# A change to a kernel

A Trainium2 kernel in raw Bass. Each change is traced through the code before it is run; then its result is given, and at the end why.

## The inputs

From the reference program:

~~~python
kernel_name = 'mk_adaln_d2_jaxref_r8_b4b77e'
~~~

The reference program's inputs, by name, type and shape:

~~~text
L0_attn_x: float32 [4, 1024, 128]
L0_attn_qkv_w: float32 [128, 384]
L0_attn_qkv_b: float32 [384]
L0_attn_out_w: float32 [128, 128]
L0_attn_out_b: float32 [128]
L0_attn_norm1_w: float32 [128]
L0_attn_norm2_w: float32 [128]
L0_attn_mlp_w1: float32 [128, 512]
L0_attn_mlp_b1: float32 [512]
L0_attn_mlp_w2: float32 [512, 128]
L0_attn_mlp_b2: float32 [128]
L0_ffn_router_w: float32 [8, 128]
L0_ffn_router_bias: float32 [8]
L0_ffn_sw1: float32 [128, 256]
L0_ffn_sw3: float32 [128, 256]
L0_ffn_sw2: float32 [256, 128]
L0_ffn_ew1: float32 [8, 128, 128]
L0_ffn_ew2: float32 [8, 128, 128]
L0_c: float32 [4, 128]
L0_wmod: float32 [128, 768]
L1_attn_Wq: float32 [128, 128]
L1_attn_Wk: float32 [128, 128]
L1_attn_Wv: float32 [128, 128]
L1_attn_Wo: float32 [128, 128]
L1_attn_Wg: float32 [128, 128]
L1_attn_bg: float32 [128]
L1_ffn_Wqkv: float32 [6, 128, 3072]
L1_ffn_q_scale: float32 [6, 64]
L1_ffn_k_scale: float32 [6, 64]
L1_ffn_Wo: float32 [6, 1024, 128]
L1_ffn_ln_g: float32 [6, 128]
L1_ffn_ln_b: float32 [6, 128]
L1_ffn_W1: float32 [6, 128, 682]
L1_ffn_b1: float32 [6, 682]
L1_ffn_W2: float32 [6, 341, 128]
L1_ffn_b2: float32 [6, 128]
L1_c: float32 [4, 128]
L1_wmod: float32 [128, 768]
~~~

## The kernel

This version passes the check below. Parts that the changes do not touch are left out, as marked.

~~~python
from contextlib import ExitStack
import concourse.bass as bass
from concourse import mybir
F32 = mybir.dt.float32
BF16 = mybir.dt.bfloat16
ALU = mybir.AluOpType
ACT = mybir.ActivationFunctionType
AX = mybir.AxisListType
ds = bass.ds
P = 128
B, L, C = 4, 1024, 128
N = B * L
TPB = L // P
NT = N // P
GW = 512
NG = N // GW
GPB = L // GW
HEADS = 16
HD = C // HEADS
VW = 32
F_MLP = 4 * C // P
EXPERTS = 8
SHARED = 256 // P
DEPTH = 6
DH = 64
INNER = HEADS * DH
PAIRS = HEADS // 2
WIN = 32
NWIN = P // WIN
KEYS = 2 * WIN
HALO = WIN
DIN = int(C * 4 * 2 / 3)
CH = [(0, 128), (128, 128), (256, DIN - 256)]
# ... lines 34 to 39 stand in the diff
    with ctx:
        def sb(name, shape, dt=F32, scope=ctx):
            return scope.enter_context(nc.sbuf_tensor(name, shape, dt))
        primed = []
        def sem(name):
            return ctx.enter_context(nc.semaphore(name))
        def step(name):
            primed.append(sem(name))
            return primed[-1]
        X = sb("X", [P, N])
        H = sb("H", [P, N])
        XSA = sb("XSA", [P, B * XSW])
        XSF = sb("XSF", [P, B * XSW])
        Wqkv = sb("Wqkv", [P, 3 * INNER])
# ... lines 54 to 60 left out
        ident = sb("ident", [P, P])
# ... lines 62 to 139 left out
        rope = sb("rope", [P, 2, TPB, 2 * DH], scope=late)
        ropel = sb("ropel", [P, 2, TPB, 2 * DH], scope=late)
        wmask = sb("wmask", [P, 2, GW], BF16, scope=late)
        identh = sb("identh", [P, P], BF16, scope=late)
# ... lines 144 to 156 stand in the diff
        pE = sb("pE", [P, INNER], scope=work)
        pT = sb("pT", [P, PAIRS, P], scope=work)
# ... lines 159 to 165 stand in the diff
        fx = sb("fx", [P, 2, GW], scope=ffn)
        gl = sb("gl", [P, 3, GW], scope=ffn)
        hg = sb("hg", [P, 3, GW], scope=ffn)
        ffn.close()
        late.close()
        PS = ctx.enter_context(nc.psum_tensor("PS", [P, 8, GW], F32))
        s_load = sem("s_load")
        s_load2 = sem("s_load2")
        s_wa = sem("s_wa")
        s_wf = sem("s_wf")
        s_out = sem("s_out")
# ... lines 177 to 182 stand in the diff
        n_mean, n_xc, n_sq, n_var = step("n_mean"), step("n_xc"), step("n_sq"), step("n_var")
        n_ve, n_ln, n_r, n_used, n_out = step("n_ve"), step("n_ln"), step("n_r"), step("n_used"), step("n_out")
        a_ht, a_qk, a_qf, a_kf = step("a_ht"), step("a_qk"), step("a_qf"), step("a_kf")
        a_abs, a_exp, a_ln, a_qsp = sem("a_abs"), step("a_exp"), step("a_ln"), step("a_qsp")
# ... lines 187 to 192 left out
        d_y, d_h2, d_x = step("d_y"), step("d_h2"), step("d_x")
        e_lg, e_sg, e_sgt, e_s, e_dve = step("e_lg"), step("e_sg"), step("e_sgt"), step("e_s"), step("e_dve")
        e_comb, e_cT, e_cTs = step("e_comb"), step("e_cT"), step("e_cTs")
        e_u, e_act, e_mul, e_down, e_y, e_x = (step("e_u"), step("e_act"), step("e_mul"), step("e_down"),
# ... lines 197 to 208 stand in the diff
        t_s, t_max, t_sub, t_exp = step("t_s"), step("t_max"), step("t_sub"), step("t_exp")
        t_pT, t_pTc, t_o, t_orec, t_on = (step("t_pT"), step("t_pTc"), step("t_o"), step("t_orec"),
                                          step("t_on"))
        t_oT, t_oTc, t_y, t_h, t_xs = step("t_oT"), step("t_oTc"), step("t_y"), step("t_h"), step("t_xs")
        h_u, h_act, h_hg, h_y, h_h, h_xs = (step("h_u"), step("h_act"), step("h_hg"), step("h_y"),
                                            step("h_h"), step("h_xs"))
        loads = [
# ... lines 216 to 222 left out
            (wr[:, :], a["router_wT"]), (rbias[:, :], a["router_bias"].broadcast_to([P, EXPERTS])),
            (sw1[:, :], a["sw1"]), (sw3[:, :], a["sw3"]), (sw2[:, :, :], a["sw2"]),
# ... lines 225 to 232 stand in the diff
            sp.dma_start(Wqkv[:, :], a["Wqkv"][ds(l, 1), :, :].rearrange("o p n -> (o p) n")).then_inc(s_wa, 16)
            sp.dma_start(Wo6[:, :, :], a["Wo"][ds(l, 1), :, :, :].rearrange("o p c n -> (o p) c n")).then_inc(s_wa, 16)
            sp.dma_start(qks[:, :, :], a["qks"][ds(l, 1), :, :].broadcast_to([P, 2, DH])).then_inc(s_wa, 16)
        def load_ffn(sp, l):
            sp.dma_start(W1[:, :], a["W1"][ds(l, 1), :, :].rearrange("o p n -> (o p) n")).then_inc(s_wf, 16)
            sp.dma_start(W2[:, :, :], a["W2"][ds(l, 1), :, :, :].rearrange("o p c n -> (o p) c n")).then_inc(s_wf, 16)
            sp.dma_start(lncol[:, :], a["lncol"][ds(l, 1), :, :].rearrange("o p n -> (o p) n")).then_inc(s_wf, 16)
            sp.dma_start(b1col[:, :], a["b1col"][ds(l, 1), :, :].rearrange("o p n -> (o p) n")).then_inc(s_wf, 16)
            sp.dma_start(b2col[:, :], a["b2col"][ds(l, 1), :, :].rearrange("o p n -> (o p) n")).then_inc(s_wf, 16)
        def wait_apart(eng, semaphore, value):
            eng.wait_ge(semaphore, value)
            eng.sem_inc(s_apart, 1)
        def end_phase(eng, n):
            eng.drain().then_inc(s_phase, 1)
            wait_apart(eng, s_phase, 4 * n + 4)
# ... lines 248 to 251 left out
        LN_MLP, ST_MLP = NG, 2 * NG
        LN_MOE, ST_MOE = NG, 3 * NG
        LN_PREP1, ST_PREP1 = 2 * NG, 4 * NG
        LN_WO1, ST_WO1 = 3 * NG, 5 * NG
        LN_FFN, ST_FFN = 4 * NG, 6 * NG
        def mean_pe(pe, src, u, bank):
            pe.wait_ge(n_xc, u + 1)
            pe.matmul(PS[:, bank, :], onesm[:, :], src, start=True, stop=True).then_inc(n_mean, 1)
        def centre_dve(dve, src, u, su, bank):
            dve.wait_ge(n_mean, u + 2)
            dve.wait_ge(n_used, su + 1)
            dve.tensor_tensor(xc[:, :], src, PS[:, bank, :], ALU.subtract).then_inc(n_xc, 1)
        def square_act(act, src, su):
            act.wait_ge(n_var, su + 1)
            act.activation(sq[:, :], src, ACT.Square).then_inc(n_sq, 1)
        def var_pe(pe, su, bank):
            pe.wait_ge(n_sq, su + 2)
            pe.wait_ge(n_ve, su + 1)
            pe.matmul(PS[:, bank, :], onesm[:, :], sq[:, :], start=True, stop=True).then_inc(n_var, 1)
        def eps_dve(dve, su, bank, eps):
# ... lines 272 to 278 stand in the diff
            act.wait_ge(n_ln, su + 2)
            act.activation(rs[:, :], rs[:, :], ACT.Exp, scale=-0.5).then_inc(n_r, 1)
        def affine_dve(dve, dst, u, su, scale, shift):
            dve.wait_ge(n_r, su + 2)
            dve.wait_ge(n_out, u + 1)
            dve.tensor_tensor(xn[:, :], xc[:, :], rs[:, :], ALU.mult).then_inc(n_used, 1)
            dve.wait_ge(n_used, su + 2)
            dve.tensor_scalar(dst, xn[:, :], scale, shift, ALU.mult, ALU.add).then_inc(n_out, 1)
# ... lines 287 to 293 left out
        def la_pe(pe, i, n, cosine):
# ... lines 295 to 311 left out
            for q in range(4):
                mm = pe.matmul(PS[:, 2 + q, :], kf[:, :], Qbd[:, 4 * q:4 * q + 4, :].rearrange("p h t -> p (h t)"),
                               start=True, stop=True)
            mm.then_inc(a_s, 1)
# ... lines 316 to 324 left out
            for h in range(HEADS):
                r = VW * (h % 4)
                mm = pe.matmul(PS[r:r + VW, 6, (h // 4) * P:(h // 4 + 1) * P], vaug[:, h, :], Pm[:, h, :],
# ... lines 328 to 331 left out
            for c in range(kinds):
                mm = pe.matmul(PS[:, 0, c * w:(c + 1) * w], ktok[:, c, :], vaug[:, :, 0:HD + 1], start=True, stop=True)
# ... lines 334 to 336 left out
            for q in range(4):
                mm = pe.transpose(PS[:, 7, q * P:(q + 1) * P], oT[:, q, :], ident[:, :])
# ... lines 339 to 371 left out
        def la_dve(dve, i, n, cosine):
# ... lines 373 to 401 left out
            dve.tensor_tensor(Pm[:, :, :], PS[:, 2:6, :].rearrange("p b (h t) -> p (b h) t", t=P),
                              cmask[:, 0 if cosine else 1, :].unsqueeze(1).broadcast_to([P, HEADS, P]),
                              ALU.mult).then_inc(a_pm, 1)
            dve.wait_ge(a_st, n + 2)
            new = stnew[:, 0:kinds, :, :].rearrange("p c h v -> p (c h) v")
            dve.tensor_tensor(new, PS[:, 0, 0:kinds * w].rearrange("p (h v) -> p h v", v=HD + 1),
                              hm9[:, 0:kinds * HEADS, :], ALU.mult).then_inc(a_stm, 1)
            dve.wait_ge(a_stm, n + 2)
            sums = state[:, 0:kinds, :, 0:HD + 1].rearrange("p c h v -> p (c h) v")
            dve.tensor_tensor(sums, sums, new, ALU.add).then_inc(a_state, 1)
            dve.wait_ge(a_ot, n + 2)
            o = PS[:, 7, :].rearrange("p (h v) -> p h v", v=VW)
            dve.tensor_scalar(nrm[:, :], o[:, :, HD], 1e-6, None, ALU.add).then_inc(a_nrm, 1)
# ... lines 415 to 417 left out
            dve.tensor_tensor(ctxt[:, :].rearrange("p (h d) -> p h d", d=HD), o[:, :, 0:HD],
                              rec[:, :].unsqueeze(2).broadcast_to([P, HEADS, HD]), ALU.mult).then_inc(a_ctx, 1)
# ... lines 420 to 423 left out
        def mlp_a_pe(pe, g):
            pe.wait_ge(d_h, g + 1)
            pe.matmul(PS[:, 2, :], wo0[:, :], group(XSA, g), start=True, stop=True).then_inc(d_wo, 1)
            var_pe(pe, ST_MLP + g, 1)
        def mlp_b_pe(pe, g):
            pe.wait_ge(n_used, ST_MLP + g + 2)
# ... lines 430 to 434 left out
            for f in range(F_MLP):
                pe.wait_ge(d_act, F_MLP * g + f + 2)
                mm = pe.matmul(PS[:, 7, :], mw2[:, f, :], hidm[:, f, :], start=(f == 0), stop=(f == F_MLP - 1))
            mm.then_inc(d_y, 1)
# ... lines 439 to 445 stand in the diff
                act.wait_ge(d_y, g + 1)
                act.activation(hidm[:, f, :], PS[:, 3 + f, :], ACT.Gelu_apprx_tanh,
                               bias=cols0[:, 4 + f:5 + f]).then_inc(d_act, 1)
        def mlp_a_dve(dve, g):
            su = ST_MLP + g
            dve.wait_ge(d_wo, g + 2)
            dve.scalar_tensor_tensor(group(H, g), PS[:, 2, :], cols0[:, 0:1], group(H, g), ALU.add, ALU.add).then_inc(d_h, 1)
# ... lines 453 to 455 left out
            dve.scalar_tensor_tensor(hin[:, ds(g % 2, 1), :], group(H, g).unsqueeze(1), cols0[:, 2:3],
                                     rs[:, :].unsqueeze(1), ALU.mult, ALU.mult).then_inc(n_used, 1)
        def mlp_b_dve(dve, g):
            dve.wait_ge(d_y, g + 2)
            dve.scalar_tensor_tensor(group(H, g), PS[:, 7, :], cols0[:, 3:4], group(H, g), ALU.add, ALU.add).then_inc(d_h2, 1)
            dve.wait_ge(d_h2, g + 2)
            dve.scalar_tensor_tensor(group(X, g), group(H, g), modcol(0, GATE_A, g), group(X, g),
                                     ALU.mult, ALU.add).then_inc(d_x, 1)
        ITEMS = SHARED + EXPERTS
        def moe_router_pe(pe, g):
            pe.wait_ge(n_out, LN_MOE + g + 2)
            pe.wait_ge(e_cTs, g + 1)
            pe.matmul(PS[0:EXPERTS, 2, :], wr[:, :], hin[:, ds(g % 2, 1), :], start=True, stop=True).then_inc(e_lg, 1)
            wait_apart(pe, e_sg, g + 2)
            for t in range(4):
                mm = pe.transpose(PS[:, 2, t * EXPERTS:(t + 1) * EXPERTS], sgT[:, t * P:(t + 1) * P],
                                  ident[0:EXPERTS, 0:EXPERTS])
            mm.then_inc(e_sgt, 1)
        def moe_weights_pe(pe, g):
            pe.wait_ge(e_comb, g + 2)
            for t in range(4):
                mm = pe.transpose(PS[0:EXPERTS, 2, t * P:(t + 1) * P], comb[:, t, :], ident[:, :])
            mm.then_inc(e_cT, 1)
        def moe_up_pe(pe, g, k):
            c = ITEMS * g + k
            pe.wait_ge(e_mul, c)
            if k < SHARED:
                first, second, rhs2 = sw1[:, k * P:(k + 1) * P], sw3[:, k * P:(k + 1) * P], hin[:, ds(g % 2, 1), :]
            else:
                first, second, rhs2 = ew1[:, k - SHARED, :], esel[:, k - SHARED, :], combT[:, :]
# ... lines 486 to 500 left out
        def moe_mul_dve(dve, g, k):
# ... lines 502 to 504 left out
            dve.tensor_tensor(hid2[:, k % 2, :], hid[:, k % 2, :], PS[:, 5 + k % 2, :], ALU.mult).then_inc(e_mul, 1)
        ROUTE = 12
        def moe_route_dve(dve, g):
# ... lines 508 to 532 left out
            dve.tensor_tensor(gsel[:, :, :], ssel[:, :, :], den[:, 3, :].unsqueeze(2).broadcast_to([P, 4, EXPERTS]), ALU.mult)
            link(dve.tensor_tensor(gelse[:, :, :], selm[:, :, :], den[:, 4, :].unsqueeze(2).broadcast_to([P, 4, EXPERTS]), ALU.mult))
            assert k[0] == ROUTE
# ... lines 536 to 578 stand in the diff
            pe.wait_ge(t_vbc, n + 2)
            for p in range(PAIRS):
                bank, at = OB[p]
                for w in range(NWIN):
                    mm = pe.matmul(PS[WIN * w:WIN * (w + 1), bank, at * VB_W:(at + 1) * VB_W],
                                   pT[:, p, WIN * w:WIN * (w + 1)], Vbd[:, w, p, :], start=True, stop=True)
# ... lines 585 to 611 stand in the diff
                    mm = pe.matmul(PS[WIN * w:WIN * (w + 1), 6 + p // 4, (p % 4) * P:(p % 4 + 1) * P],
# ... lines 613 to 643 stand in the diff
                for hd in range(2):
                    ins = act.activation(Vbd[64 * hd:64 * hd + KEYS, w, :, hd * DH:(hd + 1) * DH],
                                         v[:, :, hd * DH:(hd + 1) * DH], ACT.Copy)
            return ins
        def vc_act(act, i, n):
            act.wait_ge(t_o, n + 1)
            act.wait_ge(t_va, n + 2)
            v_windows(act, 0, (1, 3)).then_inc(t_vac, 1)
            act.wait_ge(t_vb, n + 2)
            v_windows(act, 2, (0, 2)).then_inc(t_vbc, 1)
# ... lines 654 to 671 stand in the diff
            dve.wait_ge(s_wa, 16 * loads_a * (l + 1))
            dve.tensor_tensor(ropel[:, 0, :, :], rope[:, 0, :, :],
                              qks[:, :, :].rearrange("p k d -> p (k d)").unsqueeze(1).broadcast_to([P, TPB, 2 * DH]), ALU.mult)
# ... lines 675 to 680 left out
            ins.then_inc(t_rope, 1)
            dve.wait_ge(t_rope, l + 2)
        def softmax_dve(dve, i, n):
            dve.wait_ge(t_s, n + 2)
            dve.tensor_reduce(smax[:, :], heads(two_banks(6), KEYS), AX.X, ALU.max).then_inc(t_max, 1)
            dve.wait_ge(t_max, n + 2)
            dve.wait_ge(t_exp, n + 1)
            dve.tensor_tensor(heads(ssub[:, :], KEYS), heads(two_banks(6), KEYS),
# ... lines 689 to 728 stand in the diff
                ins = dve.reciprocal(orec[:, 2 * p0:2 * (p0 + cnt)].rearrange("p (c s) -> p c s", s=2), o[:, :, 2 * DH:VB_W])
            ins.then_inc(t_orec, 1)
            dve.wait_ge(t_orec, n + 2)
            dve.wait_ge(t_oT, n + 1)
            for p0, cnt, o in spans:
                for s in range(2):
                    ins = dve.tensor_tensor(
                        On[:, :].rearrange("p (c d) -> p c d", d=2 * DH)[:, p0:p0 + cnt, s * DH:(s + 1) * DH],
                        o[:, :, s * DH:(s + 1) * DH],
                        orec[:, :].rearrange("p (c s) -> p c s", s=2)[:, p0:p0 + cnt, s:s + 1].broadcast_to([P, cnt, DH]), ALU.mult)
            ins.then_inc(t_on, 1)
        def resid_dve(dve, i, n):
# ... lines 741 to 821 stand in the diff
            pe.wait_ge(n_out, LN_FFN + n + 2)
            for c in range(3):
                c0, m = CH[c]
# ... lines 825 to 830 left out
        def ff_down_pe(pe, g, n):
            for c in range(3):
                c0, m = CH[c]
                pe.wait_ge(h_hg, 3 * n + c + 2)
                mm = pe.matmul(PS[:, 2, :], W2[0:m, c, :], hg[0:m, c, :], start=(c == 0), stop=(c == 2))
            mm.then_inc(h_y, 1)
        def ff_act(act, g, n):
            for c in range(3):
                c0, m = CH[c]
# ... lines 840 to 842 left out
        def ff_mul_dve(dve, g, n):
            for c in range(3):
                c0, m = CH[c]
                dve.wait_ge(h_act, 3 * n + c + 2)
                dve.wait_ge(h_y, n + 1)
                dve.scalar_tensor_tensor(hg[0:m, c, :], PS[0:m, 5 + c, :], b1col[0:m, c:c + 1], gl[0:m, c, :],
                                         ALU.add, ALU.mult).then_inc(h_hg, 1)
        def ff_h_dve(dve, g, n):
            dve.wait_ge(h_y, n + 2)
            dve.scalar_tensor_tensor(group(H, g), PS[:, 2, :], b2col[:, 0:1], group(H, g), ALU.add, ALU.add).then_inc(h_h, 1)
# ... lines 853 to 862 left out
        def ff_pool(pool, g, n):
            off = xs_off(pool, g)
# ... lines 865 to 878 left out
        def ff_first_pe(pe, g, n):
            ff_mean_pe(pe, g, n)
            var_pe(pe, ST_FFN + n, 1)
        def ff_sq_act(act, g, n):
            act.wait_ge(n_xc, LN_FFN + n + 2)
# ... lines 884 to 896 stand in the diff
        def ff_body_dve(dve, g, n, more):
            if more:
# ... lines 899 to 905 left out
        def _(sp):
# ... lines 907 to 913 left out
            for dst, src in late_loads:
                sp.dma_start(dst, src).then_inc(s_load2, 16)
# ... lines 916 to 920 left out
            with sp.Fori(0, NG) as g:
                sp.wait_ge(f_x, g + NG + 2)
                sp.dma_start(out[:, ds(g * GW, GW)], group(X, g)).then_inc(s_out, 16)
            sp.wait_ge(s_out, 16 * NG)
        @block.tensor
        def _(pe):
            pe.wait_ge(s_load, 16 * len(loads))
            pe.wait_ge(s_silu, 1)
            for k in range(2):
                for j in range(6):
                    o = (6 * k + j) * B
                    mm = pe.matmul(PS[:, 0, o:o + B], wmod[:, k, j * C:(j + 1) * C], scT[:, k, :], start=True, stop=True)
# ... lines 933 to 970 left out
            with pe.Fori(0, NG) as g:
# ... lines 972 to 974 left out
                mean_pe(pe, group(X, g), LN_WO1 + g, 0)
                var_pe(pe, ST_WO1 + g, 1)
            end_phase(pe, PH_WO1)
# ... lines 978 to 984 stand in the diff
                groups(pe, l, ff_first_pe, ff_body_pe)
                end_phase(pe, PH_LAYERS + 2 * l + 1)
        @block.scalar
# ... lines 988 to 993 stand in the diff
                square_act(act, xc[:, :], ST_PREP0 + 2 * g)
                rsqrt_act(act, ST_PREP0 + 2 * g)
# ... lines 996 to 1006 left out
            mlp_b_act(act, NG - 1)
            end_phase(act, PH_MLP)
# ... lines 1009 to 1015 stand in the diff
                for k in range(ITEMS):
                    moe_act(act, g, k)
            end_phase(act, PH_MOE)
# ... lines 1019 to 1027 stand in the diff
            end_phase(act, PH_ATT1)
            with act.Fori(0, NG) as g:
                act.wait_ge(n_xc, LN_WO1 + g + 2)
                square_act(act, xc[:, :], ST_WO1 + g)
                rsqrt_act(act, ST_WO1 + g)
# ... lines 1033 to 1038 stand in the diff
                groups(act, l, ff_first_act, ff_body_act)
                end_phase(act, PH_LAYERS + 2 * l + 1)
        @block.gpsimd
        def _(pool):
# ... lines 1043 to 1063 left out
            with pool.Fori(0, NG) as g:
                off = xs_off(pool, g)
# ... lines 1066 to 1082 left out
        def _(dve):
# ... lines 1084 to 1126 left out
            with dve.Fori(0, NG) as g:
# ... lines 1128 to 1136 left out
                dve.scalar_tensor_tensor(group(X, g), PS[:, 7, :], modcol(0, GATE_B, g), group(X, g),
                                         ALU.mult, ALU.add).then_inc(e_x, 1)
# ... lines 1139 to 1150 left out
            with dve.Fori(0, NG) as g:
                u, su = LN_WO1 + g, ST_WO1 + g
                dve.wait_ge(f_wo, g + 2)
                dve.scalar_tensor_tensor(group(X, g), PS[:, 2, :], modcol(1, GATE_A, g), group(X, g),
                                         ALU.mult, ALU.add).then_inc(f_x, 1)
                dve.wait_ge(f_x, g + 2)
                centre_dve(dve, group(X, g), u, su, 0)
                eps_dve(dve, su, 1, 1e-5)
                affine_dve(dve, group(H, g), u, su, modcol(1, SCALE_B, g), modcol(1, SHIFT_B, g))
# ... lines 1160 to 1165 stand in the diff
                end_phase(dve, PH_LAYERS + 2 * l)
                dve.wait_ge(s_wf, 16 * loads_f * (l + 1))
                groups(dve, l, ff_first_dve, ff_body_dve)
                end_phase(dve, PH_LAYERS + 2 * l + 1)
            with dve.Fori(0, NG) as g:
                dve.scalar_tensor_tensor(group(X, g), group(H, g), modcol(1, GATE_B, g), group(X, g),
# ... lines 1172 to 1180 stand in the diff
    k["hm9"] = np.broadcast_to(np.tile(k["hmask"], (1, 2))[:, :, None], (P, 2 * HEADS, HD + 1)).astype(f)
    causal = (rows[None, :] >= rows[:, None])
    diff = (rows[None, :] - rows[:, None]) * (np.pi / 2 / L)
# ... lines 1184 to 1193 left out
    half = np.arange(0, DH, 2)
    freq = np.arange(L)[:, None] / 10000.0 ** (half / DH)[None]
    freq = np.concatenate([freq, freq], 1)
    base = (half + 0.4 * DH) / (1.4 * DH)
# ... lines 1198 to 1211 stand in the diff
    import concourse.bacc as bacc
    from concourse import mybir as mb
    from concourse.bass_utils import run_bass_kernel_spmd as run
# ... lines 1215 to 1247 left out
    w2 = np.zeros((DEPTH, 3, P, C), np.float32)
    b1 = np.zeros((DEPTH, P, 6), np.float32)
    for c, (c0, m) in enumerate(CH):
# ... lines 1251 to 1262 left out
~~~

## The check

Each version is built for the chip and then run in the instruction-level simulator with its race detector on. The run must end, and the outputs must be finite and agree with the reference within bounds. A version can fail by a data race, a semaphore race, a deadlock, NaN or inf, wrong values, a read of memory that it has not written, or a refusal by the build. The simulator fills memory that was never written with NaN and refuses most reads of bytes that still belong to an earlier tile.

## Change 1, to the kernel above

~~~diff
--- before.py
+++ after.py
@@ -34,6 +34,7 @@
 XSW = HALO + L + 4
 QK_SCALE = 8.0
 NEG = -3.0e38
+LOG_EXP = "natural_log_exp_and_others"
 VB_W = 2 * DH + 2
 def build(nc, a, out):
     ctx = ExitStack()
@@ -144,13 +145,15 @@
         kbd = sb("kbd", [P, PAIRS, 2, HALO + P], scope=late)
         Vbd = sb("Vbd", [P, NWIN, PAIRS, VB_W], scope=late)
         work = ExitStack()
-        xt = sb("xt", [P, HALO + P], scope=work)
+        xt = sb("xt", [P, P], scope=work)
+        xv = sb("xv", [P, HALO + P], scope=work)
         sqk = sb("sqk", [P, 2, INNER], scope=work)
         ss = sb("ss", [P, 2, HEADS], scope=work)
         ssm = sb("ssm", [P, 2, HEADS], scope=work)
         rqk = sb("rqk", [P, 2, HEADS], scope=work)
         qkn = sb("qkn", [P, 2, INNER], scope=work)
         m1 = sb("m1", [P, 2, INNER], scope=work)
+        m2 = sb("m2", [P, 2, INNER], scope=work)
         qT = sb("qT", [P, PAIRS, P], scope=work)
         smax = sb("smax", [P, HEADS], scope=work)
         ssub = sb("ssub", [P, INNER], scope=work)
@@ -159,7 +162,6 @@
         orec = sb("orec", [P, HEADS], scope=work)
         On = sb("On", [P, INNER], scope=work)
         OTs = sb("OTs", [P, PAIRS, P], scope=work)
-        m2 = sqk
         rot = m1
         work.close()
         ffn = ExitStack()
@@ -177,6 +179,7 @@
         s_const = sem("s_const")
         s_phase = sem("s_phase")
         s_apart = sem("s_apart")
+        s_cast = sem("s_cast")
         s_silu = sem("s_silu")
         s_modps = sem("s_modps")
         s_mod = sem("s_mod")
@@ -197,12 +200,10 @@
                                                step("e_y"), step("e_x"))
         g_ps, g_out = step("g_ps"), step("g_out")
         f_wo, f_x, f_xs = step("f_wo"), step("f_x"), step("f_xs")
-        t_rope, t_xt, t_q, t_k = step("t_rope"), step("t_xt"), step("t_q"), step("t_k")
-        t_sqq, t_sqk, t_redq, t_redk = step("t_sqq"), step("t_sqk"), step("t_redq"), step("t_redk")
-        t_smq, t_smk, t_rq, t_rk = step("t_smq"), step("t_smk"), step("t_rq"), step("t_rk")
-        t_lnq, t_lnk = step("t_lnq"), step("t_lnk")
-        t_nq, t_nk, t_m, t_rotq, t_rotk = (step("t_nq"), step("t_nk"), step("t_m"), step("t_rotq"),
-                                           step("t_rotk"))
+        t_rope, t_xt, t_xv, t_q, t_k = step("t_rope"), step("t_xt"), step("t_xv"), step("t_q"), step("t_k")
+        t_sqq, t_sqk, t_red, t_sm = step("t_sqq"), step("t_sqk"), step("t_red"), step("t_sm")
+        t_ln, t_root, t_nq, t_nk = step("t_ln"), step("t_root"), step("t_nq"), step("t_nk")
+        t_mq, t_mk, t_rotq, t_rotk = step("t_mq"), step("t_mk"), step("t_rotq"), step("t_rotk")
         t_va, t_vb, t_vac, t_vbc = step("t_va"), step("t_vb"), step("t_vac"), step("t_vbc")
         t_qT, t_kT, t_qTc, t_kTc, t_halo = (step("t_qT"), step("t_kT"), step("t_qTc"), step("t_kTc"),
                                             step("t_halo"))
@@ -225,8 +226,8 @@
             (ew1[:, :, :], a["ew1"]), (ew2[:, :, :], a["ew2"]), (wl1[:, :, :], a["wl1"]),
             (bg1[:, :], a["bg1"]), (esel[:, :, :], a["esel"]), (low[:, :, :], a["low"]),
         ]
-        late_loads = [(rope[:, :, :, :], a["rope"]), (wmask[:, :, :], a["wmask"]),
-                      (identh[:, :], a["identh"])]
+        wmask32 = m1
+        late_loads = [(rope[:, :, :, :], a["rope"]), (wmask32[:, :, 0:GW], a["wmask"])]
         loads_a = 3
         loads_f = 5
         def load_attention(sp, l):
@@ -272,7 +273,9 @@
             dve.wait_ge(n_var, su + 2)
             dve.wait_ge(n_r, su + 1)
             dve.tensor_scalar(ve[:, :], PS[:, bank, :], eps, None, ALU.add).then_inc(n_ve, 1)
-        def rsqrt_act(act, su):
+        def rsqrt_act(act, su, switch=False):
+            if switch:
+                act.preload_act_table_set(LOG_EXP)
             act.wait_ge(n_ve, su + 2)
             act.wait_ge(n_used, su + 1)
             act.activation(rs[:, :], ve[:, :], ACT.Ln).then_inc(n_ln, 1)
@@ -439,7 +442,7 @@
         def mlp_a_act(act, g):
             act.wait_ge(d_h, g + 2)
             square_act(act, group(H, g), ST_MLP + g)
-            rsqrt_act(act, ST_MLP + g)
+            rsqrt_act(act, ST_MLP + g, switch=True)
         def mlp_b_act(act, g):
             for f in range(F_MLP):
                 act.wait_ge(d_up, F_MLP * g + f + 2)
@@ -536,43 +539,40 @@
             dve.tensor_tensor(comb[:, :, :], gsel[:, :, :], gelse[:, :, :], ALU.add).then_inc(e_comb, 1)
             dve.wait_ge(e_cT, g + 2)
             dve.tensor_copy(combT[0:EXPERTS, :], PS[0:EXPERTS, 2, :]).then_inc(e_cTs, 1)
-        def xt_pool(pool, i, n):
-            off = pool.snap((i // TPB) * XSW + (i % TPB) * P)
-            wait_apart(pool, t_vb, n + 1)
-            pool.tensor_copy(xt[:, :], XSA[:, ds(off, HALO + P)]).then_inc(t_xt, 1)
-        def two_banks(first, width=GW):
+        def two_banks(first):
             return PS[:, first:first + 2, :].rearrange("p b n -> p (b n)")
-        def qk_pe(pe, i, n):
+        def column(eng, i, at):
+            off = (i // TPB) * XSW + (i % TPB) * P + at
+            return off if isinstance(i, int) else eng.snap(off)
+        def project(pe, bank, x, kind):
+            for j in range(2):
+                c0 = kind * INNER + j * GW
+                mm = pe.matmul(PS[:, bank + j, :], x, Wqkv[:, c0:c0 + GW], start=True, stop=True)
+            return mm
+        def qk_pe(pe, i, n, older):
             pe.wait_ge(t_xt, n + 2)
-            pe.wait_ge(t_qTc, n + 1)
-            for j in range(2):
-                mm = pe.matmul(PS[:, j, :], xt[:, HALO:HALO + P], Wqkv[:, j * GW:(j + 1) * GW], start=True, stop=True)
-            mm.then_inc(t_q, 1)
-            pe.wait_ge(t_kTc, n + 1)
-            for j in range(2):
-                mm = pe.matmul(PS[:, 2 + j, :], xt[:, HALO:HALO + P], Wqkv[:, INNER + j * GW:INNER + (j + 1) * GW],
-                               start=True, stop=True)
-            mm.then_inc(t_k, 1)
-        def v_pe(pe, i, n):
-            pe.wait_ge(t_nq, n + 2)
-            for j in range(2):
-                mm = pe.matmul(PS[:, j, :], xt[:, HALO:HALO + P], Wqkv[:, 2 * INNER + j * GW:2 * INNER + (j + 1) * GW],
-                               start=True, stop=True)
-            mm.then_inc(t_va, 1)
-            pe.wait_ge(t_nk, n + 2)
-            for j in range(2):
-                mm = pe.matmul(PS[:, 2 + j, :], xt[:, 0:P], Wqkv[:, 2 * INNER + j * GW:2 * INNER + (j + 1) * GW],
-                               start=True, stop=True)
-            mm.then_inc(t_vb, 1)
+            pe.wait_ge(t_nq, n + 1)
+            project(pe, 0, xt[:, :], 0).then_inc(t_q, 1)
+            if older:
+                pe.wait_ge(t_on, n - 3 + 2)
+            pe.wait_ge(t_nk, n + 1)
+            project(pe, 2, xt[:, :], 1).then_inc(t_k, 1)
+        def v_pe(pe, i, n, newer):
+            pe.wait_ge(t_xv, n + 2)
+            if newer:
+                pe.wait_ge(t_nq, n + 2 + 2)
+            project(pe, 0, xv[:, HALO:HALO + P], 2).then_inc(t_va, 1)
+            if newer:
+                pe.wait_ge(t_nk, n + 2 + 2)
+            project(pe, 2, xv[:, 0:P], 2).then_inc(t_vb, 1)
         def eight_transposes(pe, bank, src):
             for j in range(8):
                 mm = pe.transpose(PS[:, bank + j // 4, (j % 4) * P:(j % 4 + 1) * P], src(j), ident[:, :])
             return mm
         def pT_pe(pe, i, n):
             pe.wait_ge(t_exp, n + 2)
-            pe.wait_ge(t_h, n + 1)
-            eight_transposes(pe, 4, lambda j: pE[:, j * P:(j + 1) * P]).then_inc(t_pT, 1)
-        OB = [(5, 0), (5, 1), (6, 0), (6, 1), (6, 2), (7, 0), (7, 1), (7, 2)]
+            eight_transposes(pe, 6, lambda j: pE[:, j * P:(j + 1) * P]).then_inc(t_pT, 1)
+        OB = [(3, 0), (3, 1), (4, 0), (4, 1), (4, 2), (5, 0), (5, 1), (5, 2)]
         def pv_pe(pe, i, n):
             pe.wait_ge(t_pTc, n + 2)
             pe.wait_ge(t_vac, n + 2)
@@ -585,27 +585,27 @@
             mm.then_inc(t_o, 1)
         def oT_pe(pe, i, n):
             pe.wait_ge(t_on, n + 2)
-            eight_transposes(pe, 6, lambda j: On[:, j * P:(j + 1) * P]).then_inc(t_oT, 1)
-        def qkT_pe(pe, i, n):
-            pe.wait_ge(t_rotq, n + 2)
-            pe.wait_ge(t_vac, n + 2)
-            eight_transposes(pe, 0, lambda j: rot[:, 0, j * P:(j + 1) * P]).then_inc(t_qT, 1)
-            pe.wait_ge(t_rotk, n + 2)
-            pe.wait_ge(t_vbc, n + 2)
-            eight_transposes(pe, 2, lambda j: rot[:, 1, j * P:(j + 1) * P]).then_inc(t_kT, 1)
+            eight_transposes(pe, 4, lambda j: On[:, j * P:(j + 1) * P]).then_inc(t_oT, 1)
         def wo_pe(pe, i, n):
             pe.wait_ge(t_oTc, n + 2)
-            pe.wait_ge(t_pTc, n + 2)
             for c in range(PAIRS):
                 mm = pe.matmul(PS[:, 4, 0:P], Wo6[:, c, :], OTs[:, c, :], start=(c == 0), stop=(c == PAIRS - 1))
             mm.then_inc(t_y, 1)
+        def qkT_pe(pe, i, n, older):
+            pe.wait_ge(t_rotq, n + 2)
+            pe.wait_ge(t_pTc, n + 1)
+            eight_transposes(pe, 6, lambda j: rot[:, 0, j * P:(j + 1) * P]).then_inc(t_qT, 1)
+            pe.wait_ge(t_rotk, n + 2)
+            if older:
+                pe.wait_ge(t_h, n - 2 + 2)
+            eight_transposes(pe, 4, lambda j: rot[:, 1, j * P:(j + 1) * P]).then_inc(t_kT, 1)
         def s_pe(pe, i, n):
-            pe.wait_ge(t_oTc, n + 1)
-            first = pe.snap((i % TPB + TPB - 1) // TPB)
+            first = (i % TPB + TPB - 1) // TPB
+            first = first if isinstance(i, int) else pe.snap(first)
+            pe.wait_ge(t_qTc, n + 2)
             for j in range(2):
                 pe.matmul(PS[:, 6 + j, :], identh[:, :], wmask[:, ds(first, 1), :], start=True, stop=False,
                           skip_group_check=True)
-            pe.wait_ge(t_qTc, n + 2)
             pe.wait_ge(t_kTc, n + 2)
             for p in range(PAIRS):
                 for w in range(NWIN):
@@ -613,31 +613,26 @@
                                    qT[:, p, WIN * w:WIN * (w + 1)], kbd[:, p, :, WIN * w:WIN * w + KEYS],
                                    start=False, stop=(p % 4 == 3), skip_group_check=True)
             mm.then_inc(t_s, 1)
-        def first_half_pe(pe, i, n):
-            qk_pe(pe, i, n)
-        def sqq_act(act, i, n):
-            act.wait_ge(t_q, n + 2)
-            act.wait_ge(t_rotk, n + 1)
-            act.wait_ge(t_rotq, n + 1)
-            act.activation(sqk[:, 0, :], two_banks(0), ACT.Square).then_inc(t_sqq, 1)
-        def sqk_act(act, i, n):
-            act.wait_ge(t_k, n + 2)
-            act.activation(sqk[:, 1, :], two_banks(2), ACT.Square).then_inc(t_sqk, 1)
-        def root_act(act, i, n, k):
-            sm, ln, root, used = ((t_smq, t_lnq, t_rq, t_nq), (t_smk, t_lnk, t_rk, t_nk))[k]
-            act.wait_ge(sm, n + 2)
-            act.wait_ge(used, n + 1)
-            act.activation(rqk[:, k, :], ssm[:, k, :], ACT.Ln).then_inc(ln, 1)
-            act.wait_ge(ln, n + 2)
-            act.activation(rqk[:, k, :], rqk[:, k, :], ACT.Exp, scale=-0.5).then_inc(root, 1)
         def exp_act(act, i, n):
             act.wait_ge(t_sub, n + 2)
             act.wait_ge(t_pT, n + 1)
             act.activation(pE[:, :], ssub[:, :], ACT.Exp).then_inc(t_exp, 1)
+        def sq_act(act, i, n):
+            act.wait_ge(t_q, n + 2)
+            act.wait_ge(t_red, n + 1)
+            act.activation(sqk[:, 0, :], two_banks(0), ACT.Square).then_inc(t_sqq, 1)
+            act.wait_ge(t_k, n + 2)
+            act.activation(sqk[:, 1, :], two_banks(2), ACT.Square).then_inc(t_sqk, 1)
+        def root_act(act, i, n):
+            act.wait_ge(t_sm, n + 2)
+            act.wait_ge(t_nk, n + 1)
+            act.activation(rqk[:, :, :], ssm[:, :, :], ACT.Ln).then_inc(t_ln, 1)
+            act.wait_ge(t_ln, n + 2)
+            act.activation(rqk[:, :, :], rqk[:, :, :], ACT.Exp, scale=-0.5).then_inc(t_root, 1)
         def pTc_act(act, i, n):
             act.wait_ge(t_pT, n + 2)
             act.wait_ge(t_o, n + 1)
-            act.activation(pT[:, :, :].rearrange("p c t -> p (c t)"), two_banks(4), ACT.Copy).then_inc(t_pTc, 1)
+            act.activation(pT[:, :, :].rearrange("p c t -> p (c t)"), two_banks(6), ACT.Copy).then_inc(t_pTc, 1)
         def v_windows(act, bank, windows):
             for half, w in enumerate(windows):
                 v = PS[64 * half:64 * half + KEYS, bank:bank + 2, :].rearrange("p b (c d) -> p (b c) d", d=2 * DH)
@@ -654,18 +649,17 @@
         def oTc_act(act, i, n):
             act.wait_ge(t_oT, n + 2)
             act.wait_ge(t_y, n + 1)
-            act.activation(OTs[:, :, :].rearrange("p c t -> p (c t)"), two_banks(6), ACT.Copy).then_inc(t_oTc, 1)
+            act.activation(OTs[:, :, :].rearrange("p c t -> p (c t)"), two_banks(4), ACT.Copy).then_inc(t_oTc, 1)
         def qkTc_act(act, i, n):
+            act.wait_ge(t_qT, n + 2)
             act.wait_ge(t_s, n + 1)
-            act.activation(kbd[:, :, :, 0:HALO], kbd[:, :, :, P:P + HALO], ACT.Copy).then_inc(t_halo, 1)
-            act.wait_ge(t_qT, n + 2)
-            act.activation(qT[:, :, :].rearrange("p c t -> p (c t)"), two_banks(0), ACT.Copy).then_inc(t_qTc, 1)
+            act.activation(qT[:, :, :].rearrange("p c t -> p (c t)"), two_banks(6), ACT.Copy).then_inc(t_qTc, 1)
             act.wait_ge(t_kT, n + 2)
             act.wait_ge(t_halo, n + 2)
             act.activation(kbd[0:DH, :, 0, HALO:HALO + P],
-                           PS[0:DH, 2:4, :].rearrange("p b (c t) -> p (b c) t", t=P), ACT.Copy)
+                           PS[0:DH, 4:6, :].rearrange("p b (c t) -> p (b c) t", t=P), ACT.Copy)
             act.activation(kbd[DH:2 * DH, :, 1, HALO:HALO + P],
-                           PS[DH:2 * DH, 2:4, :].rearrange("p b (c t) -> p (b c) t", t=P), ACT.Copy).then_inc(t_kTc, 1)
+                           PS[DH:2 * DH, 4:6, :].rearrange("p b (c t) -> p (b c) t", t=P), ACT.Copy).then_inc(t_kTc, 1)
         def heads(ap, width):
             return ap.rearrange("p (h d) -> p h d", d=width)
         def rope_dve(dve, l):
@@ -689,40 +683,35 @@
                               smax[:, :].unsqueeze(2).broadcast_to([P, HEADS, KEYS]), ALU.subtract).then_inc(t_sub, 1)
         def red_dve(dve, i, n):
             dve.wait_ge(t_sqq, n + 2)
-            dve.wait_ge(t_smq, n + 1)
-            dve.tensor_reduce(ss[:, 0, :], heads(sqk[:, 0, :], DH), AX.X, ALU.add).then_inc(t_redq, 1)
             dve.wait_ge(t_sqk, n + 2)
-            dve.wait_ge(t_smk, n + 1)
-            dve.tensor_reduce(ss[:, 1, :], heads(sqk[:, 1, :], DH), AX.X, ALU.add).then_inc(t_redk, 1)
+            dve.wait_ge(t_sm, n + 1)
+            dve.tensor_reduce(ss[:, :, :], sqk[:, :, :].rearrange("p k (h d) -> p k h d", d=DH), AX.X, ALU.add).then_inc(t_red, 1)
+            dve.wait_ge(t_red, n + 2)
+            dve.wait_ge(t_ln, n + 1)
+            dve.tensor_scalar(ssm[:, :, :], ss[:, :, :], 1e-24, None, ALU.max).then_inc(t_sm, 1)
         def scale_dve(dve, i, n):
-            for k, (root, done) in enumerate(((t_rq, t_nq), (t_rk, t_nk))):
-                dve.wait_ge(root, n + 2)
-                dve.wait_ge(t_m, n + 1)
+            dve.wait_ge(t_root, n + 2)
+            for k, (read, done) in enumerate(((t_mq, t_nq), (t_mk, t_nk))):
+                dve.wait_ge(read, n + 1)
                 dve.tensor_tensor(heads(qkn[:, k, :], DH), heads(two_banks(2 * k), DH),
                                   rqk[:, k, :].unsqueeze(2).broadcast_to([P, HEADS, DH]), ALU.mult).then_inc(done, 1)
         def rotate_dve(dve, i, n):
-            T = dve.snap(i % TPB) if not isinstance(i, int) else i % TPB
-            dve.wait_ge(t_nk, n + 2)
-            dve.wait_ge(t_redk, n + 2)
-            dve.wait_ge(t_kT, n + 1)
+            T = i % TPB if isinstance(i, int) else dve.snap(i % TPB)
             half = DH // 2
-            def table(c):
-                return ropel[:, c, ds(T, 1), :].rearrange("p o (k d) -> p (o k) d", k=2)\
-                    .unsqueeze(2)
-            full = [P, 2, HEADS, DH]
-            part = [P, 2, HEADS, half]
-            v = qkn[:, :, :].rearrange("p k (h d) -> p k h d", d=DH)
-            w1 = m1[:, :, :].rearrange("p k (h d) -> p k h d", d=DH)
-            w2 = m2[:, :, :].rearrange("p k (h d) -> p k h d", d=DH)
-            dve.tensor_tensor(w1, v, table(0).broadcast_to(full), ALU.mult)
-            dve.tensor_tensor(w2[:, :, :, 0:half], v[:, :, :, half:DH], table(1)[:, :, :, 0:half].broadcast_to(part), ALU.mult)
-            dve.tensor_tensor(w2[:, :, :, half:DH], v[:, :, :, 0:half], table(1)[:, :, :, half:DH].broadcast_to(part),
-                              ALU.mult).then_inc(t_m, 1)
+            for k, (given, used, done) in enumerate(((t_nq, t_qT, t_mq), (t_nk, t_kT, t_mk))):
+                def table(c, d0, d1):
+                    return ropel[:, c, ds(T, 1), k * DH + d0:k * DH + d1].broadcast_to([P, HEADS, d1 - d0])
+                dve.wait_ge(given, n + 2)
+                dve.wait_ge(used, n + 1)
+                v, w1, w2 = heads(qkn[:, k, :], DH), heads(m1[:, k, :], DH), heads(m2[:, k, :], DH)
+                dve.tensor_tensor(w1, v, table(0, 0, DH), ALU.mult)
+                dve.tensor_tensor(w2[:, :, 0:half], v[:, :, half:DH], table(1, 0, half), ALU.mult)
+                dve.tensor_tensor(w2[:, :, half:DH], v[:, :, 0:half], table(1, half, DH), ALU.mult).then_inc(done, 1)
         def onorm_dve(dve, i, n):
             dve.wait_ge(t_o, n + 2)
             p0 = 0
             spans = []
-            for bank, cnt in ((5, 2), (6, 3), (7, 3)):
+            for bank, cnt in ((3, 2), (4, 3), (5, 3)):
                 spans.append((p0, cnt, PS[:, bank, 0:cnt * VB_W].rearrange("p (c v) -> p c v", v=VB_W)))
                 p0 += cnt
             for p0, cnt, o in spans:
@@ -741,81 +730,97 @@
             dve.wait_ge(t_y, n + 2)
             h = H[:, ds(i * P, P)]
             dve.tensor_tensor(h, h, PS[:, 4, 0:P], ALU.add).then_inc(t_h, 1)
-        def floor_pool(pool, i, n):
-            for k, (red, sm, ln) in enumerate(((t_redq, t_smq, t_lnq), (t_redk, t_smk, t_lnk))):
-                pool.wait_ge(red, n + 2)
-                wait_apart(pool, ln, n + 1)
-                pool.tensor_scalar(ssm[:, k, :], ss[:, k, :], 1e-24, 1.0 / (QK_SCALE * QK_SCALE) if k == 0 else 1.0,
-                                   ALU.max, ALU.mult).then_inc(sm, 1)
+        def xt_pool(pool, i, n):
+            off = column(pool, i, HALO)
+            wait_apart(pool, t_k, n + 1)
+            pool.tensor_copy(xt[:, :], XSA[:, ds(off, P)]).then_inc(t_xt, 1)
+        def xv_pool(pool, i, n):
+            off = column(pool, i, 0)
+            wait_apart(pool, t_vb, n + 1)
+            pool.tensor_copy(xv[:, :], XSA[:, ds(off, HALO + P)]).then_inc(t_xv, 1)
+            wait_apart(pool, t_xv, n + 2)
+        def halo_pool(pool, i, n):
+            wait_apart(pool, t_s, n + 1)
+            pool.tensor_copy(kbd[:, :, :, 0:HALO], kbd[:, :, :, P:P + HALO]).then_inc(t_halo, 1)
         def rotate_pool(pool, i, n):
-            pool.wait_ge(t_m, n + 2)
-            pool.tensor_tensor(rot[:, 0, :], m1[:, 0, :], m2[:, 0, :], ALU.add).then_inc(t_rotq, 1)
-            pool.tensor_tensor(rot[:, 1, :], m1[:, 1, :], m2[:, 1, :], ALU.add).then_inc(t_rotk, 1)
+            for k, (given, done) in enumerate(((t_mq, t_rotq), (t_mk, t_rotk))):
+                pool.wait_ge(given, n + 2)
+                pool.tensor_tensor(rot[:, k, :], m1[:, k, :], m2[:, k, :], ALU.add).then_inc(done, 1)
+            wait_apart(pool, t_rotk, n + 2)
         def shift_copies(pool, dst, off, src, done, n):
             w = src.shape[-1]
             pool.tensor_copy(dst[0:64, ds(off, w)], src[0:64, :])
             pool.tensor_copy(dst[64:128, ds(off + 1, w)], src[64:128, :]).then_inc(done, 1)
             wait_apart(pool, done, n + 2)
         def xs_pool(pool, i, n):
-            off = pool.snap((i // TPB) * XSW + (i % TPB) * P + HALO) if not isinstance(i, int) else \
-                (i // TPB) * XSW + (i % TPB) * P + HALO
+            off = column(pool, i, HALO)
             wait_apart(pool, t_h, n + 2)
             shift_copies(pool, XSF, off, H[:, ds(i * P, P)], t_xs, n)
-        def att_pe(pe, i, n, new, old):
-            if new:
-                qk_pe(pe, i, n)
-            if old:
-                pT_pe(pe, i - 1, n - 1)
-                pv_pe(pe, i - 1, n - 1)
-            if new:
-                v_pe(pe, i, n)
-            if old:
-                oT_pe(pe, i - 1, n - 1)
-            if new:
-                qkT_pe(pe, i, n)
-            if old:
-                wo_pe(pe, i - 1, n - 1)
-            if new:
-                s_pe(pe, i, n)
-        def att_act(act, i, n, new, old):
-            if new:
-                sqq_act(act, i, n)
-            if old:
-                exp_act(act, i - 1, n - 1)
-            if new:
-                root_act(act, i, n, 0)
-                sqk_act(act, i, n)
-                root_act(act, i, n, 1)
-            if old:
-                pTc_act(act, i - 1, n - 1)
-            if new:
-                vc_act(act, i, n)
-            if old:
-                oTc_act(act, i - 1, n - 1)
-            if new:
-                qkTc_act(act, i, n)
-        def att_dve(dve, i, n, new, old):
-            if old:
-                softmax_dve(dve, i - 1, n - 1)
-            if new:
+        def att_pe(pe, i, n, A, B_, C_, D):
+            if D:
+                pv_pe(pe, i - 3, n - 3)
+            if A:
+                qk_pe(pe, i, n, D)
+            if C_:
+                pT_pe(pe, i - 2, n - 2)
+            if D:
+                oT_pe(pe, i - 3, n - 3)
+                wo_pe(pe, i - 3, n - 3)
+            if B_:
+                qkT_pe(pe, i - 1, n - 1, D)
+            if C_:
+                v_pe(pe, i - 2, n - 2, A)
+            if B_:
+                s_pe(pe, i - 1, n - 1)
+        def att_act(act, i, n, A, B_, C_, D):
+            if C_:
+                exp_act(act, i - 2, n - 2)
+            if A:
+                sq_act(act, i, n)
+            if C_:
+                pTc_act(act, i - 2, n - 2)
+            if D:
+                oTc_act(act, i - 3, n - 3)
+            if A:
+                root_act(act, i, n)
+            if B_:
+                qkTc_act(act, i - 1, n - 1)
+            if C_:
+                vc_act(act, i - 2, n - 2)
+        def att_dve(dve, i, n, A, B_, C_, D):
+            if C_:
+                softmax_dve(dve, i - 2, n - 2)
+            if D:
+                onorm_dve(dve, i - 3, n - 3)
+            if B_:
+                rotate_dve(dve, i - 1, n - 1)
+            if A:
                 red_dve(dve, i, n)
+            if D:
+                resid_dve(dve, i - 3, n - 3)
+            if A:
                 scale_dve(dve, i, n)
-                rotate_dve(dve, i, n)
-            if old:
-                onorm_dve(dve, i - 1, n - 1)
-                resid_dve(dve, i - 1, n - 1)
-        def att_pool(pool, i, n, new, old):
-            if new:
-                xt_pool(pool, i, n)
-                floor_pool(pool, i, n)
-                rotate_pool(pool, i, n)
-            if old:
-                xs_pool(pool, i - 1, n - 1)
+        def att_pool(pool, i, n, A, B_, C_, D):
+            if isinstance(i, int) and i == 0:
+                xt_pool(pool, 0, n)
+            if C_:
+                xv_pool(pool, i - 2, n - 2)
+            if B_:
+                halo_pool(pool, i - 1, n - 1)
+                rotate_pool(pool, i - 1, n - 1)
+            if D:
+                xs_pool(pool, i - 3, n - 3)
+            if not isinstance(i, int) or i + 1 < NT:
+                xt_pool(pool, i + 1, n + 1)
         def tiles(eng, l, body):
-            body(eng, 0, l * NT, True, False)
-            with eng.Fori(1, NT) as i:
-                body(eng, i, l * NT + i, True, True)
-            body(eng, NT, l * NT + NT, False, True)
+            def peeled(i):
+                body(eng, i, l * NT + i, *(s <= i < NT + s for s in range(4)))
+            for i in range(3):
+                peeled(i)
+            with eng.Fori(3, NT - 1) as i:
+                body(eng, i, l * NT + i, True, True, True, True)
+            for i in range(NT - 1, NT + 3):
+                peeled(i)
         def ff_mean_pe(pe, g, n):
             mean_pe(pe, XSF[:, ds(xs_group(XSF, g), GW)], LN_FFN + n, 0)
         def ff_up_pe(pe, g, n):
@@ -884,13 +889,13 @@
             square_act(act, xc[:, :], ST_FFN + n)
         def ff_first_act(act, g, n):
             ff_sq_act(act, g, n)
-            rsqrt_act(act, ST_FFN + n)
+            rsqrt_act(act, ST_FFN + n, switch=True)
         def ff_body_act(act, g, n, more):
             if more:
                 ff_sq_act(act, g + 1, n + 1)
             ff_act(act, g, n)
             if more:
-                rsqrt_act(act, ST_FFN + n + 1)
+                rsqrt_act(act, ST_FFN + n + 1, switch=True)
         def ff_first_dve(dve, g, n):
             ff_norm_dve(dve, g, n, 0)
             ff_norm_dve(dve, g, n, 1)
@@ -978,7 +983,7 @@
             end_phase(pe, PH_ZERO)
             with pe.Fori(0, DEPTH) as l:
                 pe.wait_ge(s_wa, 16 * loads_a * (l + 1))
-                pe.wait_ge(s_load2, 16 * len(late_loads))
+                pe.wait_ge(s_cast, 1)
                 tiles(pe, l, att_pe)
                 end_phase(pe, PH_LAYERS + 2 * l)
                 pe.wait_ge(s_wf, 16 * loads_f * (l + 1))
@@ -988,6 +993,7 @@
         def _(act):
             act.wait_ge(s_load, 16 * len(loads))
             act.activation(scT[:, :, :], cT[:, :, :], ACT.Silu).then_inc(s_silu, 1)
+            act.preload_act_table_set(LOG_EXP)
             end_phase(act, PH_MOD)
             with act.Fori(0, NG) as g:
                 act.wait_ge(n_xc, LN_PREP0 + g + 2)
@@ -1009,7 +1015,7 @@
             with act.Fori(0, NG) as g:
                 act.wait_ge(n_xc, LN_MOE + g + 2)
                 square_act(act, xc[:, :], ST_MOE + g)
-                rsqrt_act(act, ST_MOE + g)
+                rsqrt_act(act, ST_MOE + g, switch=True)
                 act.wait_ge(e_lg, g + 2)
                 act.wait_ge(e_sgt, g + 1)
                 act.activation(sgT[:, :], PS[0:EXPERTS, 2, :], ACT.Sigmoid).then_inc(e_sg, 1)
@@ -1019,9 +1025,10 @@
             with act.Fori(0, NG) as g:
                 act.wait_ge(n_xc, LN_PREP1 + g + 2)
                 square_act(act, xc[:, :], ST_PREP1 + g)
-                rsqrt_act(act, ST_PREP1 + g)
+                rsqrt_act(act, ST_PREP1 + g, switch=True)
                 act.wait_ge(g_ps, g + 2)
                 act.activation(group(H, g), PS[:, 2, :], ACT.Sigmoid, bias=bg1[:, 0:1]).then_inc(g_out, 1)
+            act.preload_act_table_set(LOG_EXP)
             end_phase(act, PH_PREP1)
             with act.Fori(0, NT) as i:
                 la_act(act, i, i + NT, False)
@@ -1033,6 +1040,7 @@
             end_phase(act, PH_WO1)
             end_phase(act, PH_ZERO)
             with act.Fori(0, DEPTH) as l:
+                act.preload_act_table_set(LOG_EXP)
                 tiles(act, l, att_act)
                 end_phase(act, PH_LAYERS + 2 * l)
                 act.wait_ge(s_wf, 16 * loads_f * (l + 1))
@@ -1160,6 +1168,9 @@
             end_phase(dve, PH_WO1)
             end_phase(dve, PH_ZERO)
             dve.wait_ge(s_load2, 16 * len(late_loads))
+            dve.tensor_copy(identh[:, :], ident[:, :])
+            dve.tensor_copy(wmask[:, :, :], wmask32[:, :, 0:GW]).then_inc(s_cast, 1)
+            dve.wait_ge(s_cast, 1)
             with dve.Fori(0, DEPTH) as l:
                 rope_dve(dve, l)
                 tiles(dve, l, att_dve)
@@ -1172,9 +1183,8 @@
                                          ALU.mult, ALU.add).then_inc(f_x, 1)
 def constants():
     import numpy as np
-    from ml_dtypes import bfloat16
     f = np.float32
-    k = {"ident": np.eye(P, dtype=f), "identh": np.eye(P, dtype=f).astype(bfloat16)}
+    k = {"ident": np.eye(P, dtype=f)}
     k["onesm"] = np.full((P, P), 1.0 / P, f)
     rows = np.arange(P)
     k["hmask"] = (rows[:, None] // HD == np.arange(HEADS)[None]).astype(f)
@@ -1198,14 +1208,15 @@
     scale = base[None] ** ((np.arange(L) - L // 2) / (WIN // 2))[:, None]
     scale = np.concatenate([scale, scale], 1)
     sign = np.where(np.arange(DH) < DH // 2, -1.0, 1.0)[None]
-    t = np.stack([np.concatenate([np.cos(freq) * scale, np.cos(freq) / scale], 1),
-                  np.concatenate([np.sin(freq) * scale * sign, np.sin(freq) / scale * sign], 1)])
+    scale_q = scale * QK_SCALE
+    t = np.stack([np.concatenate([np.cos(freq) * scale_q, np.cos(freq) / scale], 1),
+                  np.concatenate([np.sin(freq) * scale_q * sign, np.sin(freq) / scale * sign], 1)])
     k["rope"] = np.ascontiguousarray(t.reshape(2, TPB, P, 2 * DH).transpose(2, 0, 1, 3)).astype(f)
     q, j = rows[:, None] % WIN, np.arange(KEYS)[None]
     seen = (j >= q) & (j <= q + WIN)
     first = seen & ~((rows[:, None] < WIN) & (j < WIN))
     m = np.stack([first, seen], 1)
-    k["wmask"] = np.where(np.tile(m, (1, 1, GW // KEYS)), 0.0, NEG).astype(f).astype(bfloat16)
+    k["wmask"] = np.where(np.tile(m, (1, 1, GW // KEYS)), 0.0, NEG).astype(f)
     return k
 def kernel(**inputs):
     import numpy as np
~~~

### Trace

1. Hunks in order.
 - `LOG_EXP` is added. `xt` shrinks to `[P, P]`; `xv` and a real `m2` are added, so `m2 = sqk` goes.
 - `s_cast` is added and the `t_*` steps are renamed (`t_red`, `t_sm`, `t_ln`, `t_root`, `t_mq`, `t_mk`, `t_xv`).
 - `wmask` is loaded as fp32 into `m1` and cast by DVE; `identh` is cast from `ident`.
 - `rsqrt_act` gains `preload_act_table_set`.
 - Attention goes from two to four stages (A, B_, C_, D). PSUM becomes q/va 0-1, k/vb 2-3, O 3-5, oT/kT 4-5, y 4, pT/qT/s 6-7.
 - The halo copy moves to Pool, the floor moves to DVE, and the factor 8 moves into the rope table.

2. Space. `m2` adds 2*1024*4 = 8192 bytes and `xv`/`xt` add 512 net. The total cannot be formed, because many `sb` lines are left out. The printed large buffers (X, H, XSA, XSF, Wqkv, rope, ropel, kbd, Vbd, work) come to roughly 180 KiB against about 208 usable. No overflow is shown.

3. Mask cast. The DMA writes `m1[:, :, 0:GW]` from a `[P, 2, 512]` fp32 array, so shapes agree. DVE waits `s_load2 >= 16 * len(late_loads)` = 32, copies `identh` then `wmask`, and the second copy raises `s_cast`. VectorE is strict FIFO, so `identh` is covered as well. PE waits `s_cast` 1 before `tiles`. DVE also waits it, so `m1` is not rewritten under the cast. -3.0e38 fits bf16. The SP wait ahead of the late loads is left out; `m1` lies in the late region beside `rope`, which goes in the same loop.

4. Scale. The old factor 1/64 under the root gave 8 for q. Now `scale_q = scale * QK_SCALE` multiplies both the cos and sin halves of q only. `ssm` keeps `max(ss, 1e-24)`. The result is equal.

5. Counts. Steps are primed, so `n + 2` means tile n is done and `n + 1` means tile n-1. `tiles` peels i = 0,1,2, loops 3..30 and peels 31..34 with flags `s <= i < NT + s`. Stage A covers 0..31, B_ 1..32, C_ 2..33, D 3..34, so each stage runs 32 times per layer. `xt_pool` runs for 0 at i = 0 and i+1 for i = 0..30, which is also 32.

6. Is the wait graph cyclic? Middle trip i = 10.
 - PE `pv(7)` needs pTc(7) and vc(7), from trip 9.
 - `qk(10)` needs xt(10) (Pool, end of trip 9), t_nq(9), t_on(7) and t_nk(9). DVE onorm(7) follows softmax(8), which needs s(8) from trip 9. It closes.
 - `pT(8)` needs exp(8), first on ACT, fed by softmax(8).
 - `wo(7)` needs oTc(7), behind exp(8), sq(10) and pTc(8), all fed by earlier PE work.
 - `qkT(9)` needs rotq(9): Pool runs xv(8) (vb(7) done), halo(9) (s(8) done), then rotate. DVE rotate(9) needs t_nq(9) and qT(8). Its t_h(7) comes after red(10), which needs sq(10), and y(7).
 - `v(8)` waits `t_nq, n + 2 + 2`, that is tile 10: scale(10) needs root(10), which stands on ACT before `qkTc`. Closed.
 - `s(9)` needs qTc(9) and kTc(9), fed by qT, kT, halo(9) and s(8). Pool xs(7), then xt(11) on k(10), all available. No cycle.

7. Ends of the pipe. i = 2: `v(0)` waits for tile 2's q and k; A holds. i = 32: A is false, so `v(30)` lacks the newer waits. Banks 0-1 held v(29), whose evacuation `pv(29)` awaited in that trip; q(31) and k(31) were awaited by `v(29)` in trip 31. `onorm(29)` on bank 3 is awaited by `oT(29)`. At i = 34 only D runs. Closed.

8. PSUM banks 0-3. `qk(10)` overwrites va(7) in 0-1 with only `t_nq, n + 1` in its own code. Is v(7) still being read? `pv(7)` earlier on PE waits `t_vac` and `t_vbc` for tile 7. For bank 3, `pe.wait_ge(t_on, n - 3 + 2)` keeps k(10) off O(7). `sq_act` reads bank 3 only after `t_k`, so ACT and DVE do not meet there. For `pv(7)` into bank 3, k(9) was scaled before vb(7) was projected, and vb(7) was evacuated.

9. Banks 4-5. O(7) is read by onorm; oT waits `t_on`; wo waits `t_oTc`; kT(9) waits t_h with (n-1)-2+2, tile 7. The next `pv(8)` follows `s(9)`, which waited `t_kTc`. The order is complete, and bank 5 is freed with the oTc read.

10. Banks 6-7. s(8) is consumed before t_exp(8), hence before pT(8). qT(9) waits `t_pTc, n + 1` = tile 8. s(9) moves its mask matmuls behind `t_qTc`, so ACT has left the banks. Each bank opens with the mask's start=True.

11. SBUF reuse.
 - `qkn`: scale(10) waits `t_mq`/`t_mk` of 9.
 - `m1` and `m2`: rotate(9) waits qT(8) and kT(8), which follow Pool's adds.
 - `sqk`: sq waits `t_red` of the tile before. `ss` is guarded by `t_sm`, `ssm` by `t_ln`. `rqk` is guarded by `t_nk` alone, but the q read precedes the k read on FIFO VectorE.
 - `qT`: qkTc(9) waits s(8).
 - `kbd`: halo(9) waits s(8), then ACT writes columns 32..159 after `t_halo`. The copy is 128..159 to 0..31, disjoint and on the same partitions, so the Q7 cross-core warning does not bite.
 - `Vbd` and `pT` wait `t_o` of the tile before. `xt` waits `t_k`, `xv` waits `t_vb`.

12. Same-engine RAW. In red, `ssm` reads `ss` after `t_red, n + 2`. In root, Exp waits `t_ln`. In rotate, the three products read only `qkn` and `ropel` and write separate bytes. The Trainium skill warns that the DRAIN after every VectorE op is not a data fence; each dependent pair here has a wait.

13. Operands. `ropel[:, c, ds(T, 1), ...]` is `[P, 1, d]`, broadcast to 16 heads. Pool touches only SBUF. The xv read ends at 7*128 + 160 = 1056 of XSW = 1060. `two_banks` lost `width`; the printed callers pass one argument.

14. Table preload. `LOG_EXP` names the set that the Trainium skill says holds both exp and ln. It is called before Ln wherever Gelu or Sigmoid intervened; WO1 follows the PREP1 preload. How the builder treats this call is not shown; a refusal there is the residual risk.

15. Weighing. No cycle, unordered access or arithmetic change was found. The riskiest new access is k(i) into bank 3 over the O of tile i-3, closed by `pe.wait_ge(t_on, n - 3 + 2)`. Unseen totals and the preload call remain. The forecast is a pass.

Verdict before the run: it passes the check (chance of passing: 80 in 100).

### Result

The version failed with a data race.

~~~text
PsumBankConflict: PSUM bank conflict (core 0): PE WRITE(PS) and the earlier DVE READ(PS) both use PSUM bank 4, partitions 0-31, and nothing orders them: the earlier instruction is DVE instruction #1899 and engine PE is only synchronized with DVE instructions through #1898.
Prior Instruction I-3680 : DVE TensorTensor wait:S[t_y]>=R[DVE_tmp_3605] out=[dt.float32@H_set+3840:[[4096, 128], [1, 128]]] in=[dt.float32@H_set+3840:[[4096, 128], [1, 128]], dt.float32@PS_set+2048:[[4096, 128], [1, 128]]] op=AluOpType.add  update:S[t_h]++1
Current Instruction I-1424 :  PE Matmult out=[dt.float32@PS_set+2048:[[4096, 32], [1, 130]]] in=[dt.float32@Vbd_set+260:[[4160, 128], [1, 130]], dt.float32@pT_set+256:[[1024, 128], [1, 32]]] start_tensor_calc=True stop_tensor_calc=True tile_size=(128, 32) tile_position=(0, 0) 
~~~

## Trying a fix

The earlier instruction is `resid_dve`: its `H_set+3840` is 30 * 128, tile 30, and `PS_set+2048` is bank 4. It raises `t_h`. The current one is `pv_pe`: `Vbd_set+260` is 2 * 130 and `pT_set+256` is 2 * 128, so pair 2, which `OB` puts at bank 4. On PE only `qkT_pe` waits `t_h`, for tile i - 3. In `peeled(33)` B_ is false, so `qkT_pe` is absent, while D runs `wo_pe` and `resid_dve` for tile 30. `peeled(34)` then opens with `pv_pe` of tile 31, unordered against that read. Moving O into banks 3-5 set this off. A repair can order every `pv_pe` after the previous tile's residual read; `pv_pe` itself holds in all stage combinations. Elsewhere in the tail, `oT_pe` still waits `t_on` and `pv_pe` waits the V copies.

~~~diff
--- before.py
+++ after.py
@@ -575,4 +575,5 @@
         OB = [(3, 0), (3, 1), (4, 0), (4, 1), (4, 2), (5, 0), (5, 1), (5, 2)]
         def pv_pe(pe, i, n):
+            pe.wait_ge(t_h, n + 1)
             pe.wait_ge(t_pTc, n + 2)
             pe.wait_ge(t_vac, n + 2)
~~~

`t_h` is primed, so `n + 1` asks for the residual of tile n - 1. For tile 31 that is tile 30, whose projection PE issued one trip earlier, so no cycle arises. In full trips `qkT_pe` has already waited for the same count, and at tile 0 the prime or the earlier layer's total satisfies it. No count or space changes. What remains is a fault later in the run, in the feed-forward part, a following layer or the values, that the stop hid. Chance of passing: 86 in 100.

The patched version passed the check.

The run confirms that ordering each `pv_pe` after the preceding residual read cures the race, and that no later fault was hidden; the patched version was not run on a chip. `peeled(34)` is where the wait adds order. It stands before all eight pairs, though pairs 0 and 1 go to bank 3 and need no order against `resid_dve`. It could stand just before pair 2 instead.

## Why change 1 failed

The rule that decides the case is from the Trainium skill's PSUM page: guard PSUM by bank and 32-partition quadrant, since a TensorE write may not meet a VectorE read there. Before the change, `pT_pe` waited `t_h, n + 1` under the same `if old:` as `wo_pe`. On a chip an overlap would raise `PSUM_COLLISION`, and an early write would destroy y(30).

The trace in hindsight. Step 9 went wrong: it followed one middle trip and wrote "The order is complete". Its chain rests on kT(9) waiting for `t_h` and on `s(9)` following it, both under `if B_:`. It assumed that a B_ stage always stands between `resid_dve` and the next `pv_pe`.

Step 7 did visit the drain, but its "At i = 34 only D runs. Closed." never asked which waits vanish when B_ turns false at i = 33. It checked v's banks 0-1 and bank 3, not y in bank 4. Evaluating `s <= i < NT + s` at 33 and 34, then listing every PE wait between `wo_pe` for tile 30 and `pv_pe` for tile 31, would have shown no `t_h`.

The diff itself gave the hint: it removes `pe.wait_ge(t_h, n + 1)` from `pT_pe`, and no step asked what took over that wait at every tile. Step 15 therefore ranked the wrong access as riskiest.

To carry over. When a change deepens a software pipeline and reuses PSUM banks, list for each drain trip the waits that vanish with the stages switched off. Check that each bank's next writer is still ordered after its last reader, by its own wait or through a chain of waits.
